# A change to a kernel

A Trainium2 kernel in raw Bass. Each change is traced through the code before it is run; then its result is given, and at the end why.

## The inputs

The reference program's inputs, by name, type and shape:

~~~text
x: float32 [32, 128, 128]
cond_1024: float32 [32, 128]
ctx_1024: float32 [32, 77, 128]
mask_BxS_bf0: bool [32, 128]
mask_BxS2_bf0: bool [32, 77]
L0_xcond_q_mu: float32 [1, 1, 128]
L0_xcond_q_logsig: float32 [1, 1, 128]
L0_xcond_lnkv_g: float32 [128]
L0_xcond_lnkv_b: float32 [128]
L0_xcond_lnq_g: float32 [128]
L0_xcond_lnq_b: float32 [128]
L0_xcond_lnm_g: float32 [128]
L0_xcond_lnm_b: float32 [128]
L0_xcond_lnp_g: float32 [128]
L0_xcond_lnp_b: float32 [128]
L0_xcond_wk: float32 [128, 128]
L0_xcond_bk: float32 [128]
L0_xcond_wv: float32 [128, 128]
L0_xcond_bv: float32 [128]
L0_xcond_wq: float32 [128, 128]
L0_xcond_bq: float32 [128]
L0_xcond_wu: float32 [128, 128]
L0_xcond_bu: float32 [128]
L0_xcond_w1: float32 [128, 128]
L0_xcond_b1: float32 [128]
L0_xcond_w2: float32 [128, 128]
L0_xcond_b2: float32 [128]
L0_ffn_Wq: float32 [128, 256]
L0_ffn_bq: float32 [256]
L0_ffn_bn_gamma: float32 [32]
L0_ffn_bn_beta: float32 [32]
L0_ffn_sub_key0: float32 [32, 16]
L0_ffn_sub_key1: float32 [32, 16]
L0_ffn_expert_down: float32 [128, 128]
L0_ffn_expert_up: float32 [128, 128]
L1_xcond_attn1_wq: float32 [128, 1024]
L1_xcond_attn1_wk: float32 [128, 1024]
L1_xcond_attn1_wv: float32 [128, 1024]
L1_xcond_attn1_wo: float32 [1024, 128]
L1_xcond_attn1_bo: float32 [128]
L1_xcond_attn2_wq: float32 [128, 1024]
L1_xcond_attn2_wk: float32 [128, 1024]
L1_xcond_attn2_wv: float32 [128, 1024]
L1_xcond_attn2_wo: float32 [1024, 128]
L1_xcond_attn2_bo: float32 [128]
L1_xcond_ff_w1: float32 [128, 1024]
L1_xcond_ff_b1: float32 [1024]
L1_xcond_ff_w2: float32 [512, 128]
L1_xcond_ff_b2: float32 [128]
L1_xcond_norm1_w: float32 [128, 256]
L1_xcond_norm1_b: float32 [256]
L1_xcond_norm2_w: float32 [128, 256]
L1_xcond_norm2_b: float32 [256]
L1_xcond_norm3_w: float32 [128, 256]
L1_xcond_norm3_b: float32 [256]
L1_ffn_W_qkv: float32 [128, 384]
L1_ffn_b_qkv: float32 [384]
L1_ffn_W_gate: float32 [128, 8]
L1_ffn_b_gate: float32 [8]
L1_ffn_W_experts: float32 [8, 128, 128]
L1_ffn_b_experts: float32 [8, 128]
L2_xcond_W: float32 [128, 128]
L2_xcond_kernel: float32 [256, 384]
L2_xcond_recurrent_kernel: float32 [128, 384]
L2_xcond_bias: float32 [384]
L2_ffn_gate_w: float32 [128, 8]
L2_ffn_gate_b: float32 [8]
L2_ffn_w1: float32 [8, 128, 512]
L2_ffn_b1: float32 [8, 512]
L2_ffn_w2: float32 [8, 512, 128]
L2_ffn_b2: float32 [8, 128]
L3_xcond_n1_w: float32 [6, 256, 128]
L3_xcond_n1_b: float32 [6, 256]
L3_xcond_n2_w: float32 [6, 256, 128]
L3_xcond_n2_b: float32 [6, 256]
L3_xcond_n3_w: float32 [6, 256, 128]
L3_xcond_n3_b: float32 [6, 256]
L3_xcond_qkv_w: float32 [6, 384, 128]
L3_xcond_so_w: float32 [6, 128, 128]
L3_xcond_cq_w: float32 [6, 128, 128]
L3_xcond_ck_w: float32 [6, 128, 128]
L3_xcond_cv_w: float32 [6, 128, 128]
L3_xcond_co_w: float32 [6, 128, 128]
L3_xcond_f1_w: float32 [6, 512, 128]
L3_xcond_f1_b: float32 [6, 512]
L3_xcond_f2_w: float32 [6, 128, 512]
L3_xcond_f2_b: float32 [6, 128]
L3_ffn_W_fc: float32 [512, 128]
L3_ffn_ln_w: float32 [512]
L3_ffn_ln_b: float32 [512]
L3_ffn_W_proj: float32 [128, 512]
~~~

## The kernel

This version passes the check below. Parts that the changes do not touch are left out, as marked.

~~~python
from contextlib import ExitStack
import numpy as np
import concourse.bass as bass
from concourse import mybir
SECTIONS = "ACDEFGHI"
F32 = mybir.dt.float32
U8 = mybir.dt.uint8
BF16 = mybir.dt.bfloat16
F16 = mybir.dt.float16
ALU = mybir.AluOpType
ACT = mybir.ActivationFunctionType
AX = mybir.AxisListType
B = 32
S = 128
D = 128
CL = 77
U = 4
NG = B // U
UC = U * CL
# ... lines 20 to 31 left out
SIGNALS = [
    "loaded", "loaded_q", "stored", "vector_step", "scalar_step", "pool_step",
    "var_ready", "rstd_ready", "z_ready", "z_scaled", "drop_ready", "zT_done", "xnT_ready",
    "scores_done", "shifted", "exp_done", "turned", "pT_ready", "pv_done", "o_normed",
    "proj_done", "proj_read", "k_done", "k_read", "v_done", "v_read", "q_done", "q_read",
    "rope_done", "spread", "o_turned", "oT_ready", "mix_done", "mix_added",
    "hid_done", "hid_ready", "ffn_done", "ffn_added", "gate_done", "gate_ready",
# ... lines 39 to 45 stand in the diff
        self.eng, self.sem, self.n = eng, sem, 0
    def __call__(self, ins):
        ins.then_inc(self.sem, 1)
        self.n += 1
        self.eng.wait_ge(self.sem, self.n)
def build(nc, dram, out):
    with ExitStack() as ctx:
        def sb(name, shape, dt=F32, scope=ctx):
            return scope.enter_context(nc.sbuf_tensor(name, shape, dt))
        sem = {name: ctx.enter_context(nc.semaphore(name)) for name in SIGNALS}
# ... lines 56 to 63 left out
        ctx_tm = ctx_rows[0:CL]
        ctxT = sb("ctxT", [D, B * CL])
        condT = sb("condT", [D, B])
        ident = sb("ident", [128, 128])
# ... lines 68 to 95 left out
        def ln_vector(dve, step, r, src, dst=None, rows=128, n=U):
# ... lines 97 to 122 left out
        def attn_tensor(pe, a, keys, q_of, k_of, v_of):
# ... lines 124 to 131 left out
            def turn(n):
                N = NU * a + n
                pe.wait_ge(sem["exp_done"], N + 1)
# ... lines 135 to 157 left out
        def attn_vector(dve, step, a, keys, o_of):
            def shift(n):
# ... lines 160 to 167 left out
                nc.vector.tensor_tensor(
                    e[:, n % 2, 0:HL * keys].rearrange("p (h k) -> p h k", h=HL), view,
                    m.unsqueeze(2).broadcast_to([128, HL, keys]), ALU.subtract).then_inc(sem["shifted"], 1)
# ... lines 171 to 185 left out
        def attn_scalar(act, a, keys, scale):
            def exponential(n):
                act.wait_ge(sem["shifted"], NU * a + n + 1)
                nc.scalar.activation(e[:, n % 2, 0:HL * keys], e[:, n % 2, 0:HL * keys], ACT.Exp,
                                     scale=scale).then_inc(sem["exp_done"], 1)
# ... lines 191 to 201 left out
        def mask_keys(eng, src, km, blocks, at):
            for m in range(QUAD):
                if eng == "vector" and m < 2:
                    nc.vector.tensor_scalar(km[:, m, at], src[:, at], blocks[:, m:m + 1], None, ALU.mult).then_inc(sem["masked_v"], 1)
                if eng == "scalar" and m >= 2:
                    nc.scalar.activation(km[:, m, at], src[:, at], ACT.Copy, scale=blocks[:, m:m + 1]).then_inc(sem["masked_a"], 1)
# ... lines 208 to 216 left out
        def small_tensor(pe, first, units, keys, q_of, km_of, vt_of, low_of, ready, ready_values, meanwhile=None, area_free=None):
            rows = lambda r: slice(ROWS * r, ROWS * (r + 1))
            def scores(u):
# ... lines 220 to 223 left out
                if N >= 2:
                    pe.wait_ge(sem["exp_done"], 2 * N - 3)
# ... lines 226 to 240 left out
            def again(u):
# ... lines 242 to 245 left out
                if N >= 1:
                    pe.wait_ge(sem["exp_done"], 2 * N)
# ... lines 248 to 256 left out
            def values(u, half):
# ... lines 258 to 260 left out
                pe.wait_ge(sem["exp_done"], 2 * N + half + 1)
                if half == 0 and N >= 1:
                    pe.wait_ge(sem["o_normed"], N)
                for c in range(2):
                    r = 2 * half + c
                    for s in range(QUAD):
                        last = nc.tensor.matmul(ps[PAD_COLS * s:PAD_COLS * (s + 1), FLAT, r * S:(r + 1) * S], vt_of(u)[0:keys, QUAD * r + s, :],
                                                e[0:keys, half, (QUAD * c + s) * S:(QUAD * c + s + 1) * S], start=True, stop=True,
                                                skip_group_check=True)
# ... lines 270 to 295 left out
        def small_vector(dve, step, first, units, keys, o_of, meanwhile=None):
# ... lines 297 to 306 left out
            def split_peaks(u):
                step(nc.vector.tensor_copy(parts[:, :, 0:QUAD], by_group(peak[:])))
                nc.vector.tensor_tensor(parts[:, :, QUAD:2 * QUAD], by_group(peak[:]), parts[:, :, 0:QUAD],
                                        ALU.subtract).then_inc(sem["peaks_ready"], 1)
            def spread_peaks(u):
                dve.wait_ge(sem["peaks_turned"], first + u + 1)
                nc.vector.tensor_tensor(shift[:], ps[:, PEAKS, 0:S].unsqueeze(1).broadcast_to([128, QUAD, S]),
                                        own_row[:].unsqueeze(2).broadcast_to([128, QUAD, S]), ALU.mult).then_inc(sem["shift_ready"], 1)
            def norm(u):
# ... lines 316 to 318 left out
                nc.vector.tensor_tensor(o_of(u).rearrange("p (h d) -> p h d", d=HD), p[:, :, 0:HD],
                                        den[:].unsqueeze(2).broadcast_to([128, NH, HD]), ALU.mult).then_inc(sem["o_normed"], 1)
# ... lines 321 to 332 left out
        def small_scalar(act, first, units, keys, low=None, meanwhile=None):
            def exponential(u, half):
# ... lines 335 to 338 left out
                nc.scalar.activation(e[0:keys, half, :], ps[0:keys, AGAIN[half]:AGAIN[half] + 2, :].rearrange("p b t -> p (b t)"), ACT.Exp,
                                     bias=low(u) if low else 0.0).then_inc(sem["exp_done"], 1)
# ... lines 341 to 360 left out
        def bias_rows(step, wide, src=None):
            n = wide.shape[1]
            raw, hi, mid, at = bias_raw[:, 0:n], bias_part[:, 0, 0:n], bias_part[:, 1, 0:n], wide[0:3, :]
# ... lines 364 to 382 left out
        with nc.Block() as block:
            @block.sync
            def _(sp):
                sp.dma_start(ident[:], dram["ident"]).then_inc(sem["loaded"], 16)
                sp.dma_start(ctx_tm, dram["ctx_1024"].rearrange("b t d -> t b d")).then_inc(sem["loaded"], 16)
# ... lines 388 to 418 left out
        def stage_slots():
            with ExitStack() as st:
# ... lines 421 to 450 left out
                with nc.Block() as block:
                    @block.sync
                    def _(sp):
                        for n in names:
                            sp.dma_start(w[n][:], dram["L0_xcond_" + n]).then_inc(sem["loaded"], 16)
                        for n in cols:
                            sp.dma_start(col[n][:], dram["L0_xcond_" + n].unsqueeze(1)).then_inc(sem["loaded"], 16)
# ... lines 458 to 481 left out
                def at(k, j):
# ... lines 483 to 485 left out
                with nc.Fori(0, NG // 2) as g2:
                    with nc.Block() as block:
                        @block.vector
                        def _(dve):
# ... lines 490 to 520 left out
                            dve.wait_ge(sem["zT_done"], at(0, 1))
# ... lines 522 to 524 left out
                            for j in range(2):
                                dve.wait_ge(sem["v_done"], at(0, j))
                                nc.vector.tensor_copy(v1s[j][:, :, 0:D], per(bank(j, 2))[0:CL]).then_inc(sem["v_read"], 1)
                            for it in range(3):
                                ln(3 * it + 2, rows_of, signal="z_ready", shared=True)
                                for j in range(2):
                                    am, attn = ams[j], attns[j]
                                    dve.wait_ge(sem["scores_done"], at(it, j))
                                    step(nc.vector.tensor_reduce(am[:], per(bank(j, 2))[0:CL], AX.X, ALU.max, negate=True))
                                    nc.vector.tensor_scalar(am[:], am[:], float(D) ** 0.5, None, ALU.mult).then_inc(sem["shifted"], 1)
                                for j in range(2):
                                    ar, attn = ars[j], attns[j]
                                    dve.wait_ge(sem["exp_done"], at(it, j))
# ... lines 538 to 541 left out
                                for j in range(2):
                                    dve.wait_ge(sem["upd_done"], at(it, j))
# ... lines 544 to 546 left out
                                    nc.vector.tensor_tensor(zns[j][:, :, 0:D].rearrange("p (b u) d -> p b u d", b=2), up[:, :, :, 0:D],
                                                            ur4.unsqueeze(3).broadcast_to([128, 2, 2, D]), ALU.mult).then_inc(sem["o_normed"], 1)
                                for j in range(2):
                                    dve.wait_ge(sem["mix_done"], at(it, j))
                                    step(add_in(j))
                                ln(3 * it + 3, rows_of, signal="z_ready", shared=True)
                                for j in range(2):
                                    dve.wait_ge(sem["ffn_done"], at(it, j))
# ... lines 555 to 564 left out
                            for j in range(2):
                                dve.wait_ge(sem["gram_done"], at(0, j))
# ... lines 567 to 575 left out
                        def _(act):
# ... lines 577 to 586 left out
                            for j in range(2):
                                act.wait_ge(sem["zT_done"], at(0, j))
                                nc.scalar.activation(cTs[j][:], ps[:, bank(j, 0), 0:UC], ACT.Identity, bias=col["lnkv_b"][:],
                                                     scale=col["lnkv_g"][:]).then_inc(sem["xnT_ready"], 1)
                            for j in range(2):
                                act.wait_ge(sem["k_done"], at(0, j))
                                nc.scalar.activation(kTs[j][:], ps[:, bank(j, 1), 0:UC], ACT.Identity, bias=col["bk"][:]).then_inc(sem["k_read"], 1)
                            for it in range(3):
                                normalise(2 * it + 1, lambda u: xss[1][:, u, :])
                                for j in range(2):
                                    act.wait_ge(sem["zT_done"], at(2 * it + 1, j))
                                    turned(j, "lnq_b", "lnq_g").then_inc(sem["xnT_ready"], 1)
                                for j in range(2):
                                    act.wait_ge(sem["q_done"], at(it, j))
                                    nc.scalar.activation(qTs[j][:], ps[:, bank(j, 1), :], ACT.Identity, bias=col["bq"][:]).then_inc(sem["q_read"], 1)
                                for j in range(2):
                                    act.wait_ge(sem["shifted"], at(it, j))
# ... lines 604 to 606 left out
                                    last.then_inc(sem["exp_done"], 1)
                                for j in range(2):
                                    act.wait_ge(sem["o_turned"], at(it, j))
                                    turned(j, "bv").then_inc(sem["oT_ready"], 1)
                                normalise(2 * it + 2, lambda u: xss[1][:, u, :])
                                for j in range(2):
                                    act.wait_ge(sem["zT_done"], at(2 * it + 2, j))
                                    turned(j, "lnm_b", "lnm_g").then_inc(sem["xnT_ready"], 1)
                                for j in range(2):
                                    act.wait_ge(sem["hid_done"], at(it, j))
                                    nc.scalar.activation(qTs[j][:], ps[:, bank(j, 1), :], ACT.Gelu, bias=col["b1"][:]).then_inc(sem["hid_ready"], 1)
                        @block.tensor
                        def _(pe):
# ... lines 620 to 633 left out
                            for j in range(2):
                                pe.wait_ge(sem["xnT_ready"], at(0, j))
# ... lines 636 to 640 left out
                            pe.wait_ge(sem["k_read"], at(0, 1))
                            pe.wait_ge(sem["v_read"], at(0, 1))
                            for it in range(3):
                                turn(2 * it + 1)
                                for j in range(2):
                                    pe.wait_ge(sem["xnT_ready"], at(2 * it + 1, j))
                                    nc.tensor.matmul(ps[:, bank(j, 1), :], w["wq"][:], xnTs[j][:], start=True, stop=True).then_inc(sem["q_done"], 1)
                                for j in range(2):
                                    pe.wait_ge(sem["q_read"], at(it, j))
# ... lines 650 to 663 left out
                                    last.then_inc(sem["o_turned"], 1)
# ... lines 665 to 668 left out
                                for j in range(2):
                                    pe.wait_ge(sem["xnT_ready"], at(2 * it + 2, j))
                                    nc.tensor.matmul(ps[:, bank(j, 1), :], w["w1"][:], xnTs[j][:], start=True, stop=True).then_inc(sem["hid_done"], 1)
                                for j in range(2):
                                    pe.wait_ge(sem["hid_ready"], at(it, j))
                                    through(j, qTs[j], "w2", b2).then_inc(sem["ffn_done"], 1)
                            for j in range(2):
                                pe.wait_ge(sem["x_ready"], at(0, j))
# ... lines 677 to 683 left out
        def stage_product_keys():
            QH, KEYS, HALF, TOP, E = 8, 32, 16, 4, D
            QD = 2 * HALF
            NQ = QH * QD
            CELLS = 2 * QH
            PAD, TAKEN = 3e38, -3e38
            with ExitStack() as st:
# ... lines 691 to 720 left out
                ex = sb("C_ex", [128, 2, CELLS, KEYS], scope=st)
# ... lines 722 to 727 left out
                with nc.Block() as block:
# ... lines 729 to 739 left out
                    def _(dve):
# ... lines 741 to 772 left out
                        nc.vector.tensor_copy(keys4[:], keys[:].rearrange("p a r -> p (a r)").unsqueeze(1).broadcast_to([KEYS, 4, QD])).then_inc(sem["z_ready"], 1)
# ... lines 774 to 776 left out
                        nc.vector.tensor_tensor(kblk[:], keysT[:].unsqueeze(1).broadcast_to([128, 8, KEYS]),
                                                blocks[:].unsqueeze(2).broadcast_to([128, 8, KEYS]), ALU.mult).then_inc(sem["table_ready"], 1)
# ... lines 779 to 808 left out
                with nc.Fori(0, NG) as g:
                    with nc.Block() as block:
                        @block.vector
                        def _(dve):
                            step = Steps(dve, sem["vector_step"])
                            ln_vector(dve, step, 0, lambda u: x_all[:, g * U + u, :]).then_inc(sem["z_ready"], 1)
                            def select(u):
# ... lines 816 to 820 left out
                                nc.vector.tensor_tensor(cand[:, b, :, 0:KEYS], ps[:, b, :].rearrange("p (c k) -> p c k", k=KEYS),
                                                        rn[:, b, :].unsqueeze(2).broadcast_to([128, CELLS, KEYS]), ALU.mult).then_inc(sem["cand_ready"], 1)
# ... lines 823 to 830 left out
                                dve.wait_ge(sem["exp_done"], u + 1)
# ... lines 832 to 840 left out
                            def weigh(u):
                                b = u % 2
                                dve.wait_ge(sem["outer_ready"], u + 1)
# ... lines 844 to 858 left out
                        def _(pool):
                            ln_pool(pool, 0)
                            for u in range(U):
# ... lines 862 to 873 left out
                                last.then_inc(sem["outer_ready"], 1)
                        @block.scalar
                        def _(act):
# ... lines 877 to 880 left out
                            for u in range(U):
# ... lines 882 to 885 left out
                                if u >= 2:
                                    act.wait_ge(sem["outer_ready"], u - 1)
                                nc.scalar.activation(ex[:, b], cand[:, b, :, 0:KEYS], ACT.Exp).then_inc(sem["exp_done"], 1)
                            act.wait_ge(sem["o_turned"], 1)
                            nc.scalar.activation(yT[:], ps[:, 5, :], ACT.Copy).then_inc(sem["oT_ready"], 1)
                        @block.tensor
                        def _(pe):
# ... lines 893 to 897 left out
                            for u in range(U):
# ... lines 899 to 905 left out
                                nc.tensor.matmul(ps[:, 2 + b, 0:NQ], z_u, wq[:], start=False, stop=True,
                                                 skip_group_check=True).then_inc(sem["scores_done"], 1)
# ... lines 908 to 910 left out
                            last.then_inc(sem["o_turned"], 1)
# ... lines 912 to 934 left out
        def stage_block():
            W, INNER, NB = D // 2, NH * D // 2, NH // 2
            with ExitStack() as st:
# ... lines 938 to 998 left out
                with nc.Fori(0, NG) as g:
                    with nc.Block() as block:
# ... lines 1001 to 1069 left out
                        def _(act):
                            for a in (1, 2, 3):
# ... lines 1072 to 1074 left out
                                for u in range(U):
                                    last = nc.scalar.activation(xnT[:, u * S:(u + 1) * S], ps[:, TURN, u * S:(u + 1) * S], ACT.Identity,
                                                                bias=gb4[:, a - 1, 1, u:u + 1], scale=gb4[:, a - 1, 0, u:u + 1])
# ... lines 1078 to 1083 left out
                            for j in range(4):
                                act.wait_ge(sem["proj_done"], 64 + 2 * j + 1)
                                nc.scalar.activation(kT[:, j, :], ps[:, (64 + 2 * j) % 4, :], ACT.Gelu, bias=b1[:, 4 + j:5 + j]).then_inc(sem["q_read"], 1)
# ... lines 1087 to 1124 left out
        def route_vector(dve, step, bank, weighted):
# ... lines 1126 to 1129 left out
            nc.vector.tensor_tensor(g8, per(bank, EXPERTS), over(gsum), ALU.subtract).then_inc(sem["cand_ready"], 1)
# ... lines 1131 to 1146 left out
        def route_scalar(act):
            act.wait_ge(sem["cand_ready"], 1)
            nc.scalar.activation(gates[:, :, 0:EXPERTS], gates[:, :, 0:EXPERTS], ACT.Exp).then_inc(sem["gate_ready"], 1)
        def stage_attn_experts():
            with ExitStack() as st:
# ... lines 1152 to 1191 left out
                with nc.Fori(0, NG) as g:
                    with nc.Block() as block:
# ... lines 1194 to 1231 left out
                        def _(act):
                            act.wait_ge(sem["zT_done"], 1)
                            nc.scalar.activation(xnT[:], ps[:, TURN, :], ACT.Copy).then_inc(sem["xnT_ready"], 1)
                            for c, t in enumerate((qr, kr)):
                                act.wait_ge(sem["q_done"], c + 1)
                                nc.scalar.activation(t[:], ps[:, TURN + 1 + c, :], ACT.Identity, bias=bqk[:, c:c + 1]).then_inc(sem["q_read"], 1)
# ... lines 1238 to 1243 left out
                        def _(dve):
# ... lines 1245 to 1252 left out
                            for u in range(U):
                                dve.wait_ge(sem["expert_done"], u + 1)
                                prod = e[:, u % 2, :].rearrange("p (e f) -> p e f", f=D)
                                nc.vector.tensor_tensor(prod, ps[:, 2 * (u % 2):2 * (u % 2) + 2, :].rearrange("p b (e f) -> p (b e) f", f=D),
                                                        chosen[:, u, :].unsqueeze(2).broadcast_to([128, EXPERTS, D]), ALU.mult).then_inc(sem["expert_ready"], 1)
# ... lines 1258 to 1271 left out
        def stage_gru():
            CH, CB = 2, B // 2
            RUN = 16
            with ExitStack() as st:
                wT = sb("F_wT", [D, D], scope=st)
                gate_w = {n: sb("F_" + n, [D, 3 * D], scope=st) for n in ("x", "c", "h")}
# ... lines 1278 to 1284 stand in the diff
                stats_b = sb("F_stats", [128, B, 6], scope=st)
                mv_b = sb("F_mv", [128, B, 2], scope=st)
                veps_b = sb("F_veps", [128, B], scope=st)
                rstd_b = sb("F_rstd", [128, B], scope=st)
                gru = sb("F_gru", [D, S, B], scope=st)
                xloc = pT[:].rearrange("p b h s -> p (b h s)")[:, 0:RUN * 3 * B].rearrange("p (t i b) -> p t i b", t=RUN, i=3)
                hp = sb("F_hp", [D, B, 3], BF16, scope=st)
                hist = sb("F_hist", [D, RUN + 1, B], scope=st)
                sT = sb("F_sT", [CL, CH, CB], scope=st)
                nm = sb("F_nm", [CB, CH], scope=st)
# ... lines 1295 to 1302 stand in the diff
                zh = sb("F_zh", [D, CH, CB], scope=st)
                zt = sb("F_zt", [D, CH, CB], scope=st)
                rt = sb("F_rt", [D, CH, CB], scope=st)
                cand = sb("F_cand", [D, CH, CB], scope=st)
                t1 = sb("F_t1", [D, CH, CB], scope=st)
                loads = [(wT[:], dram["L2_xcond_W"]), (gate_w["x"][:], dram["L2_xcond_kernel"][0:D, :]),
                         (gate_w["c"][:], dram["L2_xcond_kernel"][D:2 * D, :]), (gate_w["h"][:], dram["L2_xcond_recurrent_kernel"]),
                         (bias[:], dram["L2_xcond_bias"].rearrange("(c p) -> p c", p=D))]
                SCALE = 1024.0
                PRODUCTS = [(0, 0), (0, 1), (0, 2), (1, 0), (1, 1), (2, 0)]
                with nc.Block() as block:
                    @block.sync
# ... lines 1315 to 1320 stand in the diff
                        for b in range(B):
                            last = nc.vector.bn_stats(stats_b[:, b, :], x_all[:, b, :])
                        step(last)
                        for b in range(B):
                            last = nc.vector.bn_aggr(mv_b[:, b, :], stats_b[:, b, :])
                        step(last)
                        nc.vector.tensor_scalar(veps_b[:], mv_b[:, :, 1], LN_EPS, None, ALU.add).then_inc(sem["var_ready"], 1)
                        nc.vector.tensor_copy(hist[:, RUN, :], condT[:])
                        nc.vector.memset(ones16[:], 1.0)
                        step(split(step, condT[:], lambda i: hp[:, :, i], xnT[:, 0:B]))
                        dve.wait_ge(sem["rstd_ready"], 1)
                        def normalise(g):
                            if g >= 2:
                                dve.wait_ge(sem["zT_done"], g - 1)
                            for u in range(U):
                                b = g * U + u
                                last = nc.vector.tensor_scalar(zz[:, g % 2, u, :], x_all[:, b, :], mv_b[:, b, 0:1], rstd_b[:, b:b + 1],
                                                               ALU.subtract, ALU.mult)
# ... lines 1339 to 1341 left out
                        nc.vector.tensor_scalar(bias[:, 0:2], bias[:, 0:2], 0.5, None, ALU.mult)
                        for g in range(NG):
                            mine = slice(g * U, (g + 1) * U)
# ... lines 1345 to 1347 left out
                            rest_ = xnT[:, 0:UC].rearrange("p (u k) -> p u k", u=U)
                            step(nc.vector.tensor_copy(encW[:, 0, mine, 0:CL], per(g % 2, CL)))
                            nc.vector.tensor_tensor(rest_, per(g % 2, CL), encW[:, 0, mine, 0:CL], ALU.subtract).then_inc(sem["k_read"], 1)
                            dve.wait_ge(sem["k_read"], g + 1)
                            step(nc.vector.tensor_copy(encW[:, 1, mine, 0:CL], rest_))
                            nc.vector.tensor_tensor(encW[:, 2, mine, 0:CL], rest_, encW[:, 1, mine, 0:CL], ALU.subtract)
                        for n in ("c", "h"):
                            step(split(step, gate_w[n][:], lambda i: gate_p[n][:, i, :], xnT[:, 0:3 * D]))
                    @block.gpsimd
# ... lines 1357 to 1371 stand in the diff
                            if g >= 2:
                                pe.wait_ge(sem["k_read"], g - 1)
                            nc.tensor.matmul(ps[:, g % 2, 0:UC], wT[:], ctxT[:, g * UC:(g + 1) * UC], start=True, stop=True).then_inc(sem["k_done"], 1)
                        def turn(g):
                            if g >= 2:
                                pe.wait_ge(sem["xnT_ready"], g - 1)
                            pe.wait_ge(sem["z_ready"], g + 1)
                            for u in range(U):
                                last = nc.tensor.transpose(ps[:, 2 + g % 2, u * S:(u + 1) * S], zz[:, g % 2, u, :], ident[:])
# ... lines 1381 to 1416 left out
                with nc.Fori(0, S // RUN) as n:
                    with nc.Block() as block:
                        mine = lambda c: slice(CB * c, CB * (c + 1))
                        scored = lambda k: ps[:, 4 * (k % CH), :]
                        turned_bank = lambda k: ps[:, 4 * (k % CH) + 1, :]
                        attended_bank = lambda k: ps[:, 4 * (k % CH) + 2, :]
                        gate = lambda k, i: ps[:, 4 * (k % CH) + 3, i * CB:(i + 1) * CB]
                        @block.tensor
                        def _(pe):
                            def score(k):
                                t, c = k // CH, k % CH
                                for i, made in ((2, "h_high"), (1, "h_middle"), (0, "h_low")):
                                    if t > 0:
                                        pe.wait_ge(sem[made], k - 1)
                                    for j in range(CB):
                                        b = CB * c + j
                                        last = nc.tensor.matmul(scored(k)[:, 3 * j:3 * j + 3 - i], encW[:, i, b, :], hp[:, b, 0:3 - i],
                                                                start=(i == 2 and j == 0), stop=(i == 0), skip_group_check=True)
                                last.then_inc(sem["scores_done"], 1)
                            def of_token(k):
                                t, c = k // CH, k % CH
                                if t == 0 and c == 0:
                                    pe.wait_ge(sem["x_ready"], 1)
                                if t == EARLY and c == 0:
                                    pe.wait_ge(sem["later_ready"], 1)
                                nc.tensor.matmul(ps[:, 4 * c + 3, 0:3 * CB].rearrange("p (i b) -> p i b", i=3), ident[:], xloc[:, t, :, mine(c)],
                                                 start=True, stop=False, skip_group_check=True)
                            def of_state(k, a_s):
                                c = k % CH
                                for a, b in a_s:
                                    for i in range(3):
                                        nc.tensor.matmul(gate(k, i if i < 2 else 3), gate_p["h"][:, a, i * D:(i + 1) * D], hp[:, mine(c), b],
                                                         start=False, stop=(i == 2 and a == 2), skip_group_check=True)
                            def turn_scores(k):
                                pe.wait_ge(sem["k_read"], k + 1)
# ... lines 1452 to 1471 stand in the diff
                                for b, made in ((0, "c_high"), (1, "c_middle"), (2, "c_low")):
                                    pe.wait_ge(sem[made], k + 1)
                                    for a in range(3 - b):
                                        for i in range(3):
                                            last = nc.tensor.matmul(gate(k, i), gate_p["c"][:, a, i * D:(i + 1) * D], cvp[:, c, :, b],
                                                                    start=False, stop=(b == 2), skip_group_check=True)
# ... lines 1478 to 1490 left out
                        def _(dve):
# ... lines 1492 to 1494 left out
                            def scores(k):
                                dve.wait_ge(sem["scores_done"], k + 1)
                                nc.vector.tensor_reduce(sT[:, k % CH, :], scored(k)[0:CL, 0:3 * CB].rearrange("p (j i) -> p j i", i=3), AX.X, ALU.add).then_inc(sem["k_read"], 1)
                            def maximum(k):
                                c = k % CH
                                dve.wait_ge(sem["turned"], k + 1)
                                nc.vector.tensor_reduce(nm[:, c:c + 1], turned_bank(k)[0:CB, 0:CL], AX.X, ALU.max, negate=True).then_inc(sem["cand_ready"], 1)
# ... lines 1502 to 1511 stand in the diff
                                dve.wait_ge(sem["den_done"], k + 1)
                                step(nc.vector.tensor_reduce(den[:, c, :], turned_bank(k)[:, 256:256 + 2 * CB].rearrange("p (j i) -> p j i", i=2), AX.X, ALU.add))
                                nc.vector.reciprocal(den[:, c, :], den[:, c, :])
                            def attended(k):
                                c = k % CH
                                dve.wait_ge(sem["pv_done"], k + 1)
                                step(nc.vector.tensor_reduce(t1[:, c, :], attended_bank(k)[:, 0:2 * CB].rearrange("p (j i) -> p j i", i=2), AX.X, ALU.add))
                                nc.vector.tensor_tensor(cvp[:, c, :, 0], t1[:, c, :], den[:, c, :], ALU.mult).then_inc(sem["c_high"], 1)
                                step(nc.vector.tensor_tensor(cv[:, c, :], t1[:, c, :], den[:, c, :], ALU.mult))
                                nc.vector.tensor_tensor(left[:, c, :], cv[:, c, :], cvp[:, c, :, 0], ALU.subtract)
                                nc.vector.tensor_tensor(cvp[:, c, :, 1], cv[:, c, :], cvp[:, c, :, 0], ALU.subtract).then_inc(sem["c_middle"], 1)
                                dve.wait_ge(sem["c_middle"], k + 1)
                                nc.vector.tensor_tensor(cvp[:, c, :, 2], left[:, c, :], cvp[:, c, :, 1], ALU.subtract).then_inc(sem["c_low"], 1)
                            def candidate(k):
                                c = k % CH
# ... lines 1527 to 1529 left out
                            def blend(k):
                                t, c = k // CH, k % CH
                                nc.vector.tensor_scalar(zh[:, c, :], zt[:, c, :], 1.0, 0.5, ALU.subtract, ALU.mult)
                                step(nc.vector.scalar_tensor_tensor(out=keep[:, c, :], in0=zt[:, c, :], scalar=1.0, in1=hist[:, t, mine(c)], op0=ALU.add, op1=ALU.mult))
                            def state(k):
# ... lines 1535 to 1539 left out
                                nc.vector.scalar_tensor_tensor(out=part(0), in0=keep[:, c, :], scalar=0.5, in1=t1[:, c, :],
                                                               op0=ALU.mult, op1=ALU.subtract).then_inc(sem["h_high"], 1)
# ... lines 1542 to 1544 left out
                                nc.vector.tensor_tensor(part(1), new, part(0), ALU.subtract).then_inc(sem["h_middle"], 1)
                                dve.wait_ge(sem["h_middle"], k + 1)
                                nc.vector.tensor_tensor(part(2), left[:, c, :], part(1), ALU.subtract).then_inc(sem["h_low"], 1)
# ... lines 1548 to 1560 left out
                            dve.wait_ge(sem["h_low"], HALVES)
                            nc.vector.tensor_copy(gru[:, bass.ds(n * RUN, RUN), :], hist[:, 1:RUN + 1, :])
                        @block.gpsimd
                        def _(pool):
                            nc.gpsimd.tensor_copy(xloc[:, EARLY:RUN], tok[:, bass.ds(n * RUN + EARLY, RUN - EARLY)]).then_inc(sem["later_ready"], 1)
                        @block.scalar
                        def _(act):
# ... lines 1568 to 1574 stand in the diff
                                for i, dst in ((1, rt), (0, zt)):
                                    nc.scalar.activation(dst[:, c, :], gate(k, i), ACT.Tanh, bias=bias[:, i:i + 1],
                                                         scale=0.5).then_inc(sem["gate_ready"], 1)
                            def candidates(k):
                                c = k % CH
                                act.wait_ge(sem["hid_done"], k + 1)
                                nc.scalar.activation(cand[:, c, :], t1[:, c, :], ACT.Tanh, bias=bias[:, 2:3]).then_inc(sem["hid_ready"], 1)
# ... lines 1582 to 1603 left out
        def stage_moe():
            with ExitStack() as st:
# ... lines 1606 to 1634 left out
                with nc.Fori(0, NG) as g:
                    with nc.Block() as block:
# ... lines 1637 to 1662 left out
                        def relu_job(eng, k):
# ... lines 1664 to 1668 left out
                            if k % 2 == 0:
                                nc.scalar.activation(dst, src, ACT.Relu, bias=b1[:, x, c:c + 1]).then_inc(sem["q_read"], 1)
# ... lines 1671 to 1704 left out
        def stage_layers():
            with ExitStack() as st:
# ... lines 1707 to 1820 left out
                with nc.Fori(0, LAYERS) as l:
                    with nc.Block() as block:
# ... lines 1823 to 1845 left out
                        def _(pe):
# ... lines 1847 to 1860 left out
                            def outputs(a, p, part, m):
                                if part == 0:
# ... lines 1863 to 1868 left out
                                    last.then_inc(sem["o_turned"], 1)
# ... lines 1870 to 1933 left out
                            for g in range(NG):
                                mine = ctxT[:, g * UC:(g + 1) * UC]
# ... lines 1936 to 1978 left out
                        def _(act):
                            def affine(r, g):
                                act.wait_ge(sem["zT_done"], NG * r + g + 1)
                                for u in range(U):
                                    b = U * g + u
                                    last = nc.scalar.activation(xnT2[g % 2][:, u * S:(u + 1) * S], ps[:, 4 + g % 2, u * S:(u + 1) * S], ACT.Identity,
                                                                bias=gb[:, r, 1, b:b + 1], scale=gb[:, r, 0, b:b + 1])
                                last.then_inc(sem["xnT_ready"], 1)
                            def take_out(a, p):
                                act.wait_ge(sem["o_turned"], PAIRS * a + p + 1)
# ... lines 1989 to 2032 left out
                            for g in range(NG):
                                for c in range(4):
# ... lines 2035 to 2037 left out
                                    nc.scalar.activation(hid[:, g % 2, c, :], ps[:, c, :], ACT.Gelu, bias=f1b[:, c:c + 1]).then_inc(sem["hid_ready"], 1)
# ... lines 2039 to 2041 left out
                        def _(dve):
# ... lines 2043 to 2067 left out
                            def add_outputs(a, p):
                                dve.wait_ge(sem["mix_done"], PAIRS * a + p + 1)
                                at = slice(2 * p, 2 * p + 2)
# ... lines 2071 to 2087 left out
                            nc.vector.tensor_tensor(gb[:].rearrange("p n c b -> p (n c) b"),
                                                    ps[:, gb_bank, 0:6 * B].rearrange("p (n b) -> p n b", b=B),
                                                    nb[:].rearrange("p n c -> p (n c)").unsqueeze(2).broadcast_to([D, 6, B]), ALU.add).then_inc(sem["gate_ready"], 1)
# ... lines 2091 to 2253 left out
                sp.dma_start(out.rearrange("b t d -> t b d"), x_all[:]).then_inc(sem["stored"], 16)
                sp.wait_ge(sem["stored"], 16)
# ... lines 2256 to 2306 left out
~~~

## The check

Each version is built for the chip and then run in the instruction-level simulator with its race detector on. The run must end, and the outputs must be finite and agree with the reference within bounds. A version can fail by a data race, a semaphore race, a deadlock, NaN or inf, wrong values, a read of memory that it has not written, or a refusal by the build. The simulator fills memory that was never written with NaN and refuses most reads of bytes that still belong to an earlier tile.

## Change 1, to the kernel above

~~~diff
--- before.py
+++ after.py
@@ -39,7 +39,7 @@
     "upd_done", "upd_ready", "expert_done", "expert_ready", "x_ready", "gram_done",
     "peaks_turned", "half_peaked", "shift_ready", "again_done", "o_read", "o_flipped",
     "peaks_ready", "low_ready", "masked_a", "masked_v", "saved", "table_ready", "outer_ready", "cand_ready",
-    "h_high", "h_middle", "h_low", "c_high", "c_middle", "c_low", "w_high", "w_low", "den_done", "later_ready",
+    "h_high", "h_middle", "h_low", "c_high", "c_middle", "c_low", "w_high", "w_low", "den_done", "later_ready", "stacked_even", "stacked_odd",
 ]
 class Steps:
     def __init__(self, eng, sem):
@@ -1278,7 +1278,10 @@
                 gate_p = {n: sb("F_p" + n, [D, 3, 3 * D], BF16, scope=st) for n in ("c", "h")}
                 bias = sb("F_bias", [D, 3], scope=st)
                 encW = sb("F_encW", [D, 3, B, 128], BF16, scope=st)
-                ctxp = sb("F_ctxp", [CL, 3, B, D], BF16, scope=st)
+                PARTS, BOTH = 3, 2
+                FROM = PARTS * CL - 128
+                cut = sb("F_cut", [CL, 2, PARTS, U, D], BF16, scope=st)
+                stacked = sb("F_stacked", [128, BOTH, B, D], BF16, scope=st)
                 tok = sb("F_tok", [D, S, 3, B], scope=st)
                 zz = e[:, 0, :].rearrange("p (j u d) -> p j u d", j=2, u=U)
                 zzT = e[:, 1, :].rearrange("p (j n) -> p j n", j=2)
@@ -1295,8 +1298,8 @@
                 den = sb("F_den", [D, CH, CB], scope=st)
                 keep = sb("F_keep", [D, CH, CB], scope=st)
                 ones16 = sb("F_ones16", [128, 128], F16, scope=st)
-                ex = sb("F_ex", [CB, CH, CL], scope=st)
-                eT = sb("F_eT", [CL, CH, CB, 2], F16, scope=st)
+                ex = sb("F_ex", [CB, CH, PARTS * CL], scope=st)
+                eT = sb("F_eT", [128, CH, BOTH, CB, 2], F16, scope=st)
                 cv = sb("F_cv", [D, CH, CB], scope=st)
                 cvp = sb("F_cvp", [D, CH, CB, 3], BF16, scope=st)
                 left = sb("F_left", [D, CH, CB], scope=st)
@@ -1315,6 +1318,17 @@
                     def _(sp):
                         for dst, src in loads:
                             sp.dma_start(dst, src, allow_slow_non_contiguous=True).then_inc(sem["loaded"], 16)
+                        sp.wait_ge(sem["saved"], 1)
+                        for g in range(NG):
+                            mine, w = slice(g * U, (g + 1) * U), g % 2
+                            sp.wait_ge(sem["outer_ready"], g + 1)
+                            sp.dma_start(stacked[0:CL, 0, mine, :], cut[:, w, 0]).then_inc(sem[("stacked_even", "stacked_odd")[w]], 16)
+                            sp.dma_start(stacked[CL:128, 0, mine, :], cut[0:128 - CL, w, 1]).then_inc(sem[("stacked_even", "stacked_odd")[w]], 16)
+                            sp.dma_start(stacked[128 - FROM:128 - CL, 1, mine, :],
+                                         cut[128 - CL:CL, w, 1]).then_inc(sem[("stacked_even", "stacked_odd")[w]], 16)
+                            sp.dma_start(stacked[128 - CL:128, 1, mine, :], cut[:, w, 2]).then_inc(sem[("stacked_even", "stacked_odd")[w]], 16)
+                        sp.wait_ge(sem["stacked_even"], 16 * 4 * NG // 2)
+                        sp.wait_ge(sem["stacked_odd"], 16 * 4 * NG // 2)
                     @block.vector
                     def _(dve):
                         step = Steps(dve, sem["vector_step"])
@@ -1357,15 +1371,19 @@
                     def _(pool):
                         step = Steps(pool, sem["pool_step"])
                         nc.gpsimd.memset(encW[:, :, :, CL:128], 0.0)
+                        nc.gpsimd.memset(stacked[0:32, 1], 0.0).then_inc(sem["saved"], 1)
                         pool.wait_ge(sem["var_ready"], 1)
                         nc.gpsimd.tensor_tensor(rstd_b[:], veps_b[:], neghalf[:, 0:B], ALU.pow).then_inc(sem["rstd_ready"], 1)
                         for g in range(NG):
-                            mine = slice(g * U, (g + 1) * U)
+                            mine, w = slice(g * U, (g + 1) * U), g % 2
                             rest_ = xs[0:CL]
-                            step(nc.gpsimd.tensor_copy(ctxp[:, 0, mine, :], ctx_tm[:, mine, :]))
-                            step(nc.gpsimd.tensor_tensor(rest_, ctx_tm[:, mine, :], ctxp[:, 0, mine, :], ALU.subtract))
-                            step(nc.gpsimd.tensor_copy(ctxp[:, 1, mine, :], rest_))
-                            step(nc.gpsimd.tensor_tensor(ctxp[:, 2, mine, :], rest_, ctxp[:, 1, mine, :], ALU.subtract))
+                            if g >= 2:
+                                pool.wait_ge(sem[("stacked_even", "stacked_odd")[w]], 16 * 4 * (g // 2))
+                            step(nc.gpsimd.tensor_copy(cut[:, w, 0], ctx_tm[:, mine, :]))
+                            step(nc.gpsimd.tensor_tensor(rest_, ctx_tm[:, mine, :], cut[:, w, 0], ALU.subtract))
+                            step(nc.gpsimd.tensor_copy(cut[:, w, 1], rest_))
+                            nc.gpsimd.tensor_tensor(cut[:, w, 2], rest_, cut[:, w, 1], ALU.subtract).then_inc(sem["outer_ready"], 1)
+                            pool.wait_ge(sem["outer_ready"], g + 1)
                     @block.tensor
                     def _(pe):
                         def keys(g):
@@ -1452,20 +1470,18 @@
                                 nc.tensor.transpose(turned_bank(k)[0:CB, 0:CL], sT[:, k % CH, :], ident[0:CL, 0:CL]).then_inc(sem["turned"], 1)
                             def turn_weights(k):
                                 pe.wait_ge(sem["exp_done"], k + 1)
-                                nc.tensor.transpose(turned_bank(k)[0:CL, 128:128 + CB], ex[:, k % CH, :], ident[0:CB, 0:CB]).then_inc(sem["o_turned"], 1)
+                                for m, at in enumerate((0, FROM)):
+                                    last = nc.tensor.transpose(turned_bank(k)[:, 128 + m * CB:128 + (m + 1) * CB], ex[:, k % CH, at:at + 128], ident[0:CB, 0:CB])
+                                last.then_inc(sem["o_turned"], 1)
                             def attend(k):
                                 c = k % CH
-                                for i in (2, 1, 0):
-                                    m = 2 if i < 2 else 1
-                                    if i == 2:
-                                        pe.wait_ge(sem["w_high"], k + 1)
-                                    if i == 1:
-                                        pe.wait_ge(sem["w_low"], k + 1)
-                                        nc.tensor.matmul(turned_bank(k)[:, 256:256 + 2 * CB], ones16[0:CL, :], eT[:, c].rearrange("p j i -> p (j i)"),
-                                                         start=True, stop=True, skip_group_check=True).then_inc(sem["den_done"], 1)
-                                    for j in range(CB):
-                                        last = nc.tensor.matmul(attended_bank(k)[:, 2 * j:2 * j + m], ctxp[:, i, CB * c + j, :], eT[:, c, j, 0:m],
-                                                                start=(i == 2 and j == 0), stop=(i == 0), skip_group_check=True)
+                                pe.wait_ge(sem["w_low"], k + 1)
+                                nc.tensor.matmul(turned_bank(k)[:, 256:256 + 2 * CB], ones16[0:CL, :], eT[0:CL, c, 0].rearrange("p j i -> p (j i)"),
+                                                 start=True, stop=True, skip_group_check=True).then_inc(sem["den_done"], 1)
+                                for j in range(CB):
+                                    for m in range(BOTH):
+                                        last = nc.tensor.matmul(attended_bank(k)[:, 2 * j:2 * j + 2], stacked[:, m, CB * c + j, :], eT[:, c, m, j, :],
+                                                                start=(m == 0), stop=(m == 1), skip_group_check=True)
                                 last.then_inc(sem["pv_done"], 1)
                             def late(k):
                                 c = k % CH
@@ -1502,10 +1518,10 @@
                             def turned(k):
                                 c = k % CH
                                 dve.wait_ge(sem["o_turned"], k + 1)
-                                src = turned_bank(k)[0:CL, 128:128 + CB]
-                                nc.vector.tensor_scalar(eT[:, c, :, 0], src, SCALE, None, ALU.mult).then_inc(sem["w_high"], 1)
+                                src = turned_bank(k)[:, 128:128 + BOTH * CB].rearrange("p (m j) -> p m j", m=BOTH)
+                                nc.vector.tensor_scalar(eT[:, c, :, :, 0], src, SCALE, None, ALU.mult).then_inc(sem["w_high"], 1)
                                 dve.wait_ge(sem["w_high"], k + 1)
-                                nc.vector.scalar_tensor_tensor(out=eT[:, c, :, 1], in0=src, scalar=SCALE, in1=eT[:, c, :, 0],
+                                nc.vector.scalar_tensor_tensor(out=eT[:, c, :, :, 1], in0=src, scalar=SCALE, in1=eT[:, c, :, :, 0],
                                                                op0=ALU.mult, op1=ALU.subtract).then_inc(sem["w_low"], 1)
                             def denominators(k):
                                 c = k % CH
@@ -1568,7 +1584,7 @@
                             def exponentials(k):
                                 c = k % CH
                                 act.wait_ge(sem["cand_ready"], k + 1)
-                                nc.scalar.activation(ex[:, c, :], turned_bank(k)[0:CB, 0:CL], ACT.Exp, bias=nm[:, c:c + 1]).then_inc(sem["exp_done"], 1)
+                                nc.scalar.activation(ex[:, c, :].rearrange("p (i k) -> p i k", i=PARTS), turned_bank(k)[0:CB, 0:CL].unsqueeze(1).broadcast_to([CB, PARTS, CL]), ACT.Exp, bias=nm[:, c:c + 1]).then_inc(sem["exp_done"], 1)
                             def gates(k):
                                 c = k % CH
                                 act.wait_ge(sem["gate_done"], k + 1)
~~~

### Trace

1. The hunks in order.
- `SIGNALS`: adds `stacked_even`, `stacked_odd`.
- Buffers: `ctxp` goes; `cut` [77, 2, 3, 4, 128] bf16 and `stacked` [128, 2, 32, 128] bf16 come, with `PARTS`=3, `BOTH`=2, `FROM`=3*77-128=103.
- `ex` grows to [16, 2, 231]; `eT` to [128, 2, 2, 16, 2] fp16.
- Sync: waits `saved`, then four SBUF-to-SBUF DMAs per g, two final waits.
- Pool: memset of `stacked[0:32, 1]`, splits into `cut`, increments `outer_ready`.
- Tensor: two transposes in `turn_weights`; `attend` runs 2 matmuls per column pair, without its `w_high` wait.
- Vector `turned`: operands [128, 2, 16].
- Scalar `exponentials`: writes three copies.

2. Space per partition. `ctxp` was 3*32*128*2 = 24576 B. `cut` is 2*3*4*128*2 = 6144 and `stacked` 2*32*128*2 = 16384, together 22528. `ex` goes from 616 to 1848 B and `eT` from 128 to 256. Net: -2048 + 1232 + 128 = -688 B. The stage shrinks. The semaphore list holds about seventy names, under the 256 on the core, of which some are reserved.

3. Does the row layout cover every part once? Number the stacked positions 0..230: part 0 at 0..76, part 1 at 77..153, part 2 at 154..230. Half 0 holds positions 0..127: `stacked[0:CL, 0]` takes part 0, and `stacked[CL:128, 0]` takes `cut[0:51, w, 1]`, 51 rows on each side. Half 1 has partition p at position 103+p. `stacked[128 - FROM:128 - CL, 1]` is 25:51, 26 rows, from `cut[51:77, w, 1]`; partition 25 is position 128, which is row 51 of part 1. `stacked[51:128, 1]` is 77 rows of part 2, starting at position 154. Partitions 0..24 repeat positions 103..127 and must be zero; `memset(stacked[0:32, 1], 0.0)` supplies that for all 32 batches.

4. Memset against DMA: partitions 25..31 of half 1 are written by both. The memset increments `saved`, and `sp.wait_ge(sem["saved"], 1)` stands before the first of those DMAs. The memset comes ahead of Pool's `var_ready` wait, so nothing printed blocks it. Whether an omitted line of this block also uses `saved` is not visible. The order holds as printed.

5. Is the DMA source complete? At g=0 Pool writes `cut[:, 0, 0]`, then `rest_`, then `cut[:, 0, 1]`, each under `step`, which waits for completion. The last subtraction carries `outer_ready` 1. SP waits for 1, so all three parts have landed. At g=7, w=1, it waits for 8. `rest_` is rewritten in the next trip only after `pool.wait_ge(sem["outer_ready"], g + 1)`, which closes the hazard on the shared `xs` rows, including across Q7 cores.

6. Can Pool overwrite `cut` under a running DMA? At g=2 it waits `stacked_even` >= 64; g=0 issued four DMAs of 16. The Trainium skill's DMA page warns that two in-flight DMAs sharing a semaphore can satisfy an intermediate count early. Here 64 is the sum of everything issued so far: the g=2 DMAs need `outer_ready` 3, which comes after this very wait. At g=3 the odd semaphore likewise stands at 64; at g=6 the even wait is 64*3=192 after g=0,2,4. The even/odd split keeps g+1's DMAs from contributing. The final waits are 16*4*8//2 = 256, which is 4 groups times 64. Every destination has landed before SP leaves the block, and the later Fori blocks read afterwards.

7. Could this form a cycle? SP for g needs Pool g; Pool g needs SP g-2. Pool also needs `var_ready` from Vector, whose producer does not need the new signals. SP issues all `loads` before its new waits, so consumers of `loaded` are not held. No cycle.

8. DMA legality: all endpoints are SBUF, partitions are in dim 0, shapes are [rows, 4, 128] on both sides, and inner runs are contiguous. Start partitions 25, 51 and 77 occur only on DMAs; the memset starts at 0. bf16 to bf16, so no cast on SP's queue.

9. Scalar: the output `ex[:, c, :]` viewed as [16, 3, 77] takes [16, 77] of PSUM broadcast with a zero step. Only the source repeats, and the bias is `nm[:, c:c+1]` on 16 partitions. All 231 columns are written before `exp_done`.

10. Transposes: `ex[:, c, 0:128]` and `ex[:, c, 103:231]` are [16, 128], giving [128, 16] at columns 128:144 and 144:160 of the bank. Scores sit at 0:77 and denominators at 256:288, so the printed columns do not overlap. The increment is on the second transpose; the TensorE page says matmuls complete in program order, so it covers both. Scalar's read of the bank finished at `exp_done`, which PE waits for.

11. Vector: `src` is [128, 2, 16] in fp32 PSUM; outputs are `eT[:, c, :, :, 0]` and `[..., 1]`, both [128, 2, 16]. The second op reads the first's output after the `w_high` wait. It has one PSUM tensor input and one SBUF input, which is legal. All 128 partitions of `eT` are written before `w_low`.

12. Is the removed PE wait on `w_high` missed? `pe.wait_ge(sem["w_low"], k + 1)` now precedes everything in `attend`, and Vector issued `w_low`'s op only after `w_high` was met. It also means Vector has finished reading `turned_bank(k)` before the denominator matmul writes that bank. Does waiting earlier deadlock? Between the two Vector ops stands only its own wait, so PE needs nothing further from itself. The first attended matmul now runs later than before, which cannot open the WAR against `attended(k-2)`.

13. Accumulation: for j=0, m=0 has `start=True` over columns 0:2, m=1 adds. For j=1 the start clears the written bits of the whole bank, yet the PSUM page says data stays. Pair 0 is already complete, and no later matmul accumulates on it. At j=15 columns 30:32 close. No group is open while another starts in that bank; the gates use bank 4c+3.

14. Values: half 0 gives part0·w plus part1[0:51]·w; half 1 gives 0·w, part1[51:77]·w and part2·w, for both high and low fp16 weights. The old code left out part 2 times low; the new one adds it, a more exact sum. `attended` still reduces pairs over 0:32. The denominator uses `eT[0:CL, c, 0]`, positions 0..76, one copy of the weights, with layout (j i) as before. The factor 1024 cancels.

15. Reuse of `ex` and `eT` at k+2: `turned(k+2)` writes the same slot as k. The Vector chain through `pv_done` in `attended(k)` covers the read of `eT`; the issue order of these calls is in omitted lines but unaltered, and `last` still carries `pv_done` after every read of `stacked` and `eT`. For `ex`, `o_turned` still marks the last read.

16. Weighing: no printed fault. The riskiest new access is Pool's rewrite of `cut` at g >= 2, closed by `pool.wait_ge(sem[...][w], 16 * 4 * (g // 2))` on a parity semaphore whose total is exact. Next is the overlapped zero strip, closed by `saved`. The forecast is that the version passes.

Verdict before the run: it passes the check (chance of passing: 90 in 100).

### Result

The version passed the check. It also gave the right result on a Trainium2 chip.

## Why change 1 passed

A near version failed with a semaphore race:

~~~text
SemaphoreRace: Pool (I-4365) waits for semaphore $102 stored >= 64, which can be met by SP (I-4105) (incremented it to 16), SP (I-4106) (incremented it to 32), SP (I-4107) (incremented it to 48), SP (I-4108) (incremented it to 64) and also by SP (I-4106) (incremented it to 32), SP (I-4107) (incremented it to 48), SP (I-4108) (incremented it to 64), SP (I-4110) (incremented it to 80): on hardware the wait may pass after either.
~~~

From that version to this one:

~~~diff
--- before.py
+++ after.py
@@ -40,5 +40,5 @@
     "peaks_turned", "half_peaked", "shift_ready", "again_done", "o_read", "o_flipped",
     "peaks_ready", "low_ready", "masked_a", "masked_v", "saved", "table_ready", "outer_ready", "cand_ready",
-    "h_high", "h_middle", "h_low", "c_high", "c_middle", "c_low", "w_high", "w_low", "den_done", "later_ready",
+    "h_high", "h_middle", "h_low", "c_high", "c_middle", "c_low", "w_high", "w_low", "den_done", "later_ready", "stacked_even", "stacked_odd",
 ]
 class Steps:
@@ -1323,10 +1323,11 @@
                             mine, w = slice(g * U, (g + 1) * U), g % 2
                             sp.wait_ge(sem["outer_ready"], g + 1)
-                            sp.dma_start(stacked[0:CL, 0, mine, :], cut[:, w, 0]).then_inc(sem["stored"], 16)
-                            sp.dma_start(stacked[CL:128, 0, mine, :], cut[0:128 - CL, w, 1]).then_inc(sem["stored"], 16)
+                            sp.dma_start(stacked[0:CL, 0, mine, :], cut[:, w, 0]).then_inc(sem[("stacked_even", "stacked_odd")[w]], 16)
+                            sp.dma_start(stacked[CL:128, 0, mine, :], cut[0:128 - CL, w, 1]).then_inc(sem[("stacked_even", "stacked_odd")[w]], 16)
                             sp.dma_start(stacked[128 - FROM:128 - CL, 1, mine, :],
-                                         cut[128 - CL:CL, w, 1]).then_inc(sem["stored"], 16)
-                            sp.dma_start(stacked[128 - CL:128, 1, mine, :], cut[:, w, 2]).then_inc(sem["stored"], 16)
-                        sp.wait_ge(sem["stored"], 16 * 4 * NG)
+                                         cut[128 - CL:CL, w, 1]).then_inc(sem[("stacked_even", "stacked_odd")[w]], 16)
+                            sp.dma_start(stacked[128 - CL:128, 1, mine, :], cut[:, w, 2]).then_inc(sem[("stacked_even", "stacked_odd")[w]], 16)
+                        sp.wait_ge(sem["stacked_even"], 16 * 4 * NG // 2)
+                        sp.wait_ge(sem["stacked_odd"], 16 * 4 * NG // 2)
                     @block.vector
                     def _(dve):
@@ -1378,5 +1379,5 @@
                             rest_ = xs[0:CL]
                             if g >= 2:
-                                pool.wait_ge(sem["stored"], 16 * 4 * (g - 1))
+                                pool.wait_ge(sem[("stacked_even", "stacked_odd")[w]], 16 * 4 * (g // 2))
                             step(nc.gpsimd.tensor_copy(cut[:, w, 0], ctx_tm[:, mine, :]))
                             step(nc.gpsimd.tensor_tensor(rest_, ctx_tm[:, mine, :], cut[:, w, 0], ALU.subtract))
~~~

Pool refills the two halves of `cut` while SP copies them out, so the easiest break is the rewrite of half `w` at `g >= 2` under a DMA still reading it.

In the near version every copy incremented `stored`, and Pool waited for `16 * 4 * (g - 1)`, which is 64 at g = 2. Trip 0 issues four DMAs, I-4105 to I-4108. I-4110 is likely the first DMA of trip 1, which only needs `outer_ready` 2 and can be in flight too. The message says 64 can come from 4105 to 4108 or from 4106, 4107, 4108 and 4110. In the second case I-4105, likely the read of `cut[:, 0, 0]`, may be unfinished when Pool overwrites it.

The rule is in the message and in the Trainium skill's DMA page: DMAs are not completed in issue order, and two in flight on one semaphore can fill each other's count.

Here trips of each parity have their own semaphore. Pool waits for `16 * 4 * (g // 2)`, 64 at g = 2 and g = 3 and 192 at g = 6 and g = 7. That equals all that parity has issued, because its next DMAs need `outer_ready` g + 1, which Pool raises only after this wait. SP's final waits of 256 each cover four trips of four DMAs. The version passed the check and was right on a chip.

The trace in hindsight. The forecast was right. Step 6 decided it: it asked whether 64 is an exact total, found that the g = 2 DMAs need `outer_ready` 3, and named the parity split as what keeps the neighbouring trip's DMAs out of the count. The near version's message shows that same hazard. Step 4 rested on left-out lines for other uses of `saved`, and step 15 on the omitted order of the Vector calls; the passing run settles both doubts for this version. Recounts agree: 24576 B against 22528 B, net -688 B, and rows 25:51 filled by `cut[51:77, w, 1]`.

To carry over. When a double buffer is drained by DMAs and an intermediate semaphore count frees a slot, check that every increment of that semaphore which the wait does not count is ordered after the wait or after the increments it counts; DMAs of the other slot that are ordered after neither need a semaphore of their own.
